# LayerNorm inverse standard deviation: ScalarE activation function and VectorE Newton refinement

A Trainium2 kernel in raw Bass, reviewed for correctness before it was run.

## The reference

~~~python
import numpy as np
import jax
import jax.numpy as jnp
def _softmax(x, axis=-1):
    return jax.nn.softmax(x, axis=axis)
def _gelu(x):
    return jax.nn.gelu(x, approximate=True)
def _silu(x):
    return jax.nn.silu(x)
def _sigmoid(x):
    return jax.nn.sigmoid(x)
def _layernorm(x, axis=-1, eps=1e-05):
    m = jnp.mean(x, axis=axis, keepdims=True)
    v = jnp.var(x, axis=axis, keepdims=True)
    return (x - m) / jnp.sqrt(v + eps)
def _scatter_add(tgt, idx, src, axis=0):
    return tgt.at[idx].add(src)
def _segment_sum(src, seg, n):
    return jax.ops.segment_sum(src, seg, n)
kernel_name = 'mk_gps_d1_gnn_r8_a2d5f0'
def setup_inputs(seed: int=0):
    np.random.seed(seed)
    _w = jnp.asarray
    def _rec_inputs():
        import jax
        import jax.numpy as jnp
        _gk = jax.random.key(seed)
        x = -8.776e-05 + 1 * jax.random.normal(jax.random.fold_in(_gk, 1), (1250, 512), jnp.float32)
        src = jax.random.randint(jax.random.fold_in(_gk, 2), (20000,), 0, 1250, jnp.int32)
        dst = jnp.minimum((1250 * jax.random.uniform(jax.random.fold_in(_gk, 3), (20000,)) ** 2.0).astype(jnp.int32), 9999)
        _o = jnp.argsort(dst, stable=True)
        src = src[_o]
        dst = dst[_o]
        return (x, src, dst)
    x, src, dst = _rec_inputs()
    def _L0_gnn_setup():
        import jax, jax.numpy as jnp
        import numpy as np
        N_NODES = 1250
        def gnn_layer(x, W, b, src, dst):
            h = x @ W.T + b
            msgs = h[src]
            agg = jax.ops.segment_sum(msgs, dst, num_segments=N_NODES)
            return jax.nn.relu(agg)
        key = jax.random.key(seed)
        ks = jax.random.split(key, 6)
        d_in, d_hid, d_out = (512, 512, 512)
        E = 20000
        x = jax.random.normal(ks[0], (N_NODES, d_in), dtype=jnp.float32)
        edge_index = jax.random.randint(ks[1], (2, E), 0, N_NODES, dtype=jnp.int64)
        s_in = 1.0 / np.sqrt(d_in)
        s_hid = 1.0 / np.sqrt(d_hid)
        W1 = jax.random.uniform(ks[2], (d_hid, d_in), jnp.float32, -s_in, s_in)
        b1 = jax.random.uniform(ks[3], (d_hid,), jnp.float32, -s_in, s_in)
        W2 = jax.random.uniform(ks[4], (d_out, d_hid), jnp.float32, -s_hid, s_hid)
        b2 = jax.random.uniform(ks[5], (d_out,), jnp.float32, -s_hid, s_hid)
        return {'x': x, 'edge_index': edge_index, 'W1': W1, 'b1': b1, 'W2': W2, 'b2': b2}
    _L0_gnn_all = _L0_gnn_setup()
    _L0_gnn_in = {k: v for k, v in _L0_gnn_all.items() if k in ('W1', 'b1', 'W2', 'b2')}
    del _L0_gnn_all
    def _L0_mix_setup():
        import jax, jax.numpy as jnp
        import numpy as np
        B, N, C = (8, 512, 512)
        key = jax.random.key(seed)
        ks = jax.random.split(key, 6)
        s = 1.0 / np.sqrt(C)
        return {'x': jax.random.normal(ks[0], (B, N, C), jnp.float32), 'Wq': jax.random.normal(ks[1], (C, C), jnp.float32) * s, 'Wk': jax.random.normal(ks[2], (C, C), jnp.float32) * s, 'Wv': jax.random.normal(ks[3], (C, C), jnp.float32) * s, 'W1': jax.random.normal(ks[4], (C, C), jnp.float32) * s, 'W2': jax.random.normal(ks[5], (C, C), jnp.float32) * s}
    _L0_mix_all = _L0_mix_setup()
    _L0_mix_in = {k: v for k, v in _L0_mix_all.items() if k in ('Wq', 'Wk', 'Wv', 'W1', 'W2')}
    del _L0_mix_all
    def _L0_ffn_setup():
        import jax, jax.numpy as jnp
        import numpy as np
        EPS = 1e-06
        SINKHORN_ITERS = 8
        TEMPERATURE = 1.0
        B, N, D = (4, 1024, 512)
        E, OUT = (8, 512)
        H = 1
        def _sinkhorn(logits):
            t = jnp.log(jnp.clip(logits, EPS)) / TEMPERATURE
            for _ in range(SINKHORN_ITERS):
                t = t - jax.nn.logsumexp(t, axis=-2, keepdims=True)
                t = t - jax.nn.logsumexp(t, axis=-1, keepdims=True)
            return jnp.exp(t)
        key = jax.random.key(seed)
        k1, k2, k3 = jax.random.split(key, 3)
        x = jax.random.normal(k1, (B, N, D), dtype=jnp.float32)
        gate_weight = jax.random.normal(k2, (H, D, E), dtype=jnp.float32)
        experts = jax.random.normal(k3, (E, D, OUT), dtype=jnp.float32) * 0.02
        return {'x': x, 'gate_weight': gate_weight, 'experts': experts}
    _L0_ffn_all = _L0_ffn_setup()
    _L0_ffn_in = {k: v for k, v in _L0_ffn_all.items() if k in ('gate_weight', 'experts')}
    del _L0_ffn_all
    return {'x': x, 'src': src, 'dst': dst, 'L0_gnn_W1': _L0_gnn_in['W1'], 'L0_gnn_b1': _L0_gnn_in['b1'], 'L0_gnn_W2': _L0_gnn_in['W2'], 'L0_gnn_b2': _L0_gnn_in['b2'], 'L0_mix_Wq': _L0_mix_in['Wq'], 'L0_mix_Wk': _L0_mix_in['Wk'], 'L0_mix_Wv': _L0_mix_in['Wv'], 'L0_mix_W1': _L0_mix_in['W1'], 'L0_mix_W2': _L0_mix_in['W2'], 'L0_ffn_gate_weight': _L0_ffn_in['gate_weight'], 'L0_ffn_experts': _L0_ffn_in['experts']}
def reference(x, src, dst, L0_gnn_W1, L0_gnn_b1, L0_gnn_W2, L0_gnn_b2, L0_mix_Wq, L0_mix_Wk, L0_mix_Wv, L0_mix_W1, L0_mix_W2, L0_ffn_gate_weight, L0_ffn_experts):
    import jax
    import jax.numpy as jnp
    def _L0_gnn_ref(x, edge_index, W1, b1, W2, b2):
        import jax, jax.numpy as jnp
        import numpy as np
        N_NODES = 1250
        def gnn_layer(x, W, b, src, dst):
            h = x @ W.T + b
            msgs = h[src]
            agg = jax.ops.segment_sum(msgs, dst, num_segments=N_NODES)
            return jax.nn.relu(agg)
        src, dst = (edge_index[0], edge_index[1])
        h = gnn_layer(x, W1, b1, src, dst)
        out = gnn_layer(h, W2, b2, src, dst)
        return out
    def _L0_mix_ref(x, Wq, Wk, Wv, W1, W2):
        import jax, jax.numpy as jnp
        import numpy as np
        B, N, C = (8, 512, 512)
        q = x @ Wq.T
        k = x @ Wk.T
        v = x @ Wv.T
        dim = q.shape[-1]
        q = jax.nn.softmax(q, axis=-1) * dim ** (-0.5)
        k = jax.nn.softmax(k, axis=-2)
        context = jnp.einsum('bnd,bne->bde', k, v)
        attn = jnp.einsum('bnd,bde->bne', q, context)
        x = attn + x
        return x @ W1.T @ W2.T + x
    def _L0_ffn_ref(x, gate_weight, experts):
        import jax, jax.numpy as jnp
        import numpy as np
        EPS = 1e-06
        SINKHORN_ITERS = 8
        TEMPERATURE = 1.0
        B, N, D = (4, 1024, 512)
        E, OUT = (8, 512)
        H = 1
        def _sinkhorn(logits):
            t = jnp.log(jnp.clip(logits, EPS)) / TEMPERATURE
            for _ in range(SINKHORN_ITERS):
                t = t - jax.nn.logsumexp(t, axis=-2, keepdims=True)
                t = t - jax.nn.logsumexp(t, axis=-1, keepdims=True)
            return jnp.exp(t)
        b, n, d = x.shape
        e = experts.shape[0]
        m = n // e
        xh = x[:, None, :, :]
        gate_logits = jnp.einsum('bhnd,hde->bhne', xh, gate_weight)
        gates = _sinkhorn(gate_logits)
        g_t = jnp.swapaxes(gates, -1, -2)
        vals, idx = jax.lax.top_k(g_t, m)
        gate_values = jnp.transpose(vals, (2, 0, 1, 3))[..., None]
        routed = jnp.take_along_axis(xh[:, :, None, :, :], idx[..., None], axis=3)
        routed = jnp.transpose(routed, (2, 0, 1, 3, 4))
        expert_w = experts[:, None, :, :]
        outputs = jnp.einsum('ebhmi,ehio->ebhmo', routed, expert_w)
        outputs = outputs * gate_values
        bh_idx = idx.reshape(b, 1, e * m)
        bh_vals = jnp.transpose(outputs, (1, 2, 0, 3, 4)).reshape(b, 1, e * m, outputs.shape[-1])
        def scat(i1, v1):
            return jnp.zeros((n, v1.shape[-1]), dtype=v1.dtype).at[i1].set(v1)
        routed_back = jax.vmap(jax.vmap(scat))(bh_idx, bh_vals)
        return routed_back[:, 0]
    edge_index = jnp.stack([src, dst])
    xn = _layernorm(x, axis=-1)
    x = x + _L0_gnn_ref(xn, edge_index, L0_gnn_W1, L0_gnn_b1, L0_gnn_W2, L0_gnn_b2) + _L0_mix_ref(xn[None], L0_mix_Wq, L0_mix_Wk, L0_mix_Wv, L0_mix_W1, L0_mix_W2)[0]
    x = x + _L0_ffn_ref(_layernorm(x, axis=-1)[None], L0_ffn_gate_weight, L0_ffn_experts)[0]
    return x
_drawn_inputs = setup_inputs
def setup_inputs(seed=0):
    import zlib
    import numpy as np
    out = dict(_drawn_inputs(seed))
    spreads = {}
    factors = {'L0_mix_Wq': 8.0, 'L0_mix_Wk': 8.0, 'L0_mix_Wv': 8.0, 'L0_ffn_gate_weight': 2.889}
    for name, (base, spread) in spreads.items():
        noise = np.random.default_rng([zlib.crc32(name.encode()), seed]).standard_normal(out[name].shape)
        drawn = base * np.exp(spread * noise) if base else spread * noise
        out[name] = jnp.asarray(drawn.astype(out[name].dtype))
    for name, factor in factors.items():
        out[name] = (out[name] * factor).astype(out[name].dtype)
    return out
~~~

## The kernel before

This version passed the check below.

Parts that the change does not touch are left out, as marked.

~~~python
from contextlib import ExitStack
import numpy as np
import concourse.bass as bass
from concourse import mybir
ALU = mybir.AluOpType
ACT = mybir.ActivationFunctionType
F32 = mybir.dt.float32
F32R = mybir.dt.float32r
BF16 = mybir.dt.bfloat16
F16 = mybir.dt.float16
I32 = mybir.dt.int32
I16 = mybir.dt.int16
U32 = mybir.dt.uint32
I8 = mybir.dt.int8
AX = mybir.AxisListType.X
N, D, E = 1250, 512, 20000
NE, TOPK = 8, 1250 // 8
TT = 125
NT = N // TT
C = D // 128
ET = 125
NE_T = E // ET
W = 17
VISITS = [20, 10, 8, 7] + [6] * 3 + [5] * 5 + [4] * 17 + [3] * 45
NB = len(VISITS)
NV = sum(VISITS)
SIDE = 3
NG = -(-NB // SIDE)
HOTW = SIDE * W * NT
RING_A, RING_B = 6, 16
AGAIN = 2
WHOLE = 1.5 * 2.0 ** 23
WARM = 16
CHUNKS = [(0, 416), (416, 832), (832, N)]
PARTS = [(0, 1), (1, 2), (2, 4), (4, 7), (7, NT)]
EXACT = 4096.0
LN_EPS, CLIP_EPS, SINKHORN = 1e-5, 1e-6, 8
SLOT = TOPK // 2
NS = NE * 2
RING = 6
RADIX = 3
SHIFTS = list(range(27, -1, -RADIX))
WAYS = 2 ** RADIX
HALF = NT // 2
TP = NE_T // 2
EARLY = 2
CUTS = (slice(0, 112), slice(112, TT))
SPLIT_AT = {2: (("w2", 0),), 3: (("w2", 1),), 4: (("w2", 2),), 5: (("w2", 3),), 6: (("w1", 0), ("w1", 1)),
            7: (("w1", 2),), 8: (("w1", 3),)}
KB = 1024
# ... lines 51 to 135 left out
EDGES, COLUMN = block_columns()
ORDER = [(b, s) for b in range(NB) for s in range(VISITS[b])]
# ... lines 138 to 155 left out
CHUNKS_OF_VISITS = visits_in_products()
VISITS_AT = {(unit, n): vs for unit, n, vs in CHUNKS_OF_VISITS}
IN_A = VISITS_AT["q0", 6][-1] + 1
# ... lines 159 to 164 left out
def gps_block(nc, x_in, src_t, dst_t, rows_in, gW1T, gb1, gW2T, gb2, WqT, WkT, Wv, mW1, mW2T,
              gate_w, experts, out):
    plan = psum_plan()
    scratch = nc.dram_tensor("scratch", [N, 2 * D], F32).ap()
    with ExitStack() as ctx:
# ... lines 170 to 180 left out
        def sem(name):
            return ctx.enter_context(nc.semaphore(name))
        def pair(name, shape, off, step=8):
            return at(name + "H", shape, F32R, off), at(name + "L", shape, F32R, off + step)
        X = at("X", [128, NT, D], F32, 0)
        XTH, XTL = pair("XT", [128, NT, C, 128], 20, 20)
        H1H, H1L = pair("H1", [128, NT, D], 20, 20)
        H2H, H2L = pair("H2", [128, NT, D], 20, 20)
        XNH, XNL = pair("XN", [128, NT, D], 60, 20)
        XF = at("XF", [128, NT, D], F32, 100)
        K = at("K", [128, NT, D], F32, 100)
        AT = at("AT", [128, NT, N], F32R, 60)
        TH, TL = pair("T", [128, C, D], 109)
        QTH, QTL = pair("QT", [128, 2, C, 128], 109, 4)
        Q = at("Q", [128, 3, D], F32, 117)
        bias = [at("bias1", [128, D], F32, 123), at("bias2", [128, D], F32, 119)]
        W1H, W1L = pair("W1", [128, C, D], 125)
        VPH, VPL = pair("VP", [128, C, D], 125)
        AL = at("AL", [128, NT, N], I8, 125)
        W2H, W2L = pair("W2", [128, C, D], 141)
        WVH, WVL = pair("WV", [128, C, D], 141)
        WQH, WQL = pair("WQ", [128, C, D], 173)
        G1H, G1L = pair("G1", [128, C, D], 173)
        MPH, MPL = pair("MP", [128, C, D], 157)
        G2H, G2L = pair("G2", [128, C, D], 157)
        WKH, WKL = pair("WK", [128, C, D], 173)
        EH, EL = pair("E", [128, 4, D], 173)
        CPH, CPL = pair("CP", [128, C, D], 141)
        diag = at("diag", [128, C, 128], F32, 173)
        RAW_K = at("RAW_K", [128, C, D], F32, 157)
        RAW_2 = at("RAW_2", [128, C, D], F32, 165)
        RAW_A = at("RAW_A", [128, C, D], F32, 189)
        RAW_G2 = at("RAW_G2", [128, C, D], F32, 109)
        ZH = at("ZH", [128, C, N], F32R, 137.25)
        ZL = at("ZL", [128, C, N], F32R, 173)
        AC = at("AC", [128, 2, N - CHUNKS[2][0]], F32R, 192.75)
        Y = at("Y", [128, NT, D], F32, 137.25)
        YT = at("YT", [128, 2, C, TT + 3], F32, 157.5)
        YX = at("YX", [128, RING, 2, D], F32, 137.25)
        FTH = at("FTH", [128, 2, C, SLOT + 2], F32R, 125)
        FTL = at("FTL", [128, 2, C, SLOT + 2], F32R, 128)
        FO = at("FO", [128, 4, D], F32, 100)
        experts_at = [pair(f"WE{e}", [128, C, D], o) for e, o in enumerate((109, 173, 20, 36, 52, 68, 84, 0))]
        WEH, WEL = [p[0] for p in experts_at], [p[1] for p in experts_at]
        RAW_E = [at(f"RAW_E{e}", [128, C, D], F32, o + 8) for e, o in enumerate((109, 173, 20, 36, 52, 68, 84, 0))]
        KMAX = small("KMAX", [128, D], F32, "k")
        ROWS = small("ROWS", [128, 2, 2, ET], I32, "k")
        touch = small("touch", [128, 2, NB], F32, "k")
        below = small("below", [128, NB], F32, "k")
        EDGE = at("EDGE", [128, 2, NE_T], I32, 121)
        KEYS = at("KEYS", [128, 2, NE_T], F32, 117)
        SEL = small("SEL", [128, 2, NV], F16, "p")
# ... lines 233 to 235 left out
        ESUM = small("ESUM", [128, D], F32, "p")
# ... lines 237 to 241 left out
        HOME = small("HOME", [128, NV], F32, "a")
        PLACES = small("PLACES", [128, NV], F32, "a")
        keys = at("keys", [128, 3, 2, ET], F16, areas["a"][0] / KB)
        HOT_S = small("HOT_S", [128, RING_A, 128], BF16, "a")
        edge = at("edge", [128, 2, 2, ET], F32, areas["a"][0] / KB)
        HOT_D = small("HOT_D", [128, RING_A * W * NT], BF16, "a")
        RING_S = at("RING_S", [128, RING_B, 128], BF16, 125)
        RING_D = at("RING_D", [128, RING_B, W * NT], BF16, 129)
# ... lines 250 to 252 left out
        grp = small("grp", [128, 2, 2], F32, "a")
        eps = small("eps", [128, 2], F32, "a")
        zero = small("zero", [128, 128], BF16, "a")
        stat = small("stat", [128, NT, 6], F32, "a")
        mv = small("mv", [128, NT, 2], F32, "a")
        rstd = small("rstd", [128, 4, NT], F32, "a")
        rmax = small("rmax", [128, NT], F32, "a")
        rsum = small("rsum", [128, 2, NT], F32, "a")
# ... lines 261 to 296 left out
        MASK = small("MASK", [128, NT, NE, WAYS], BF16, "m")
        THR = small("THR", [128, NE, WAYS], I32, "m")
        MET = small("MET", [128, NE, WAYS], F32, "m")
        RS = small("RS", [128, NT, SLOT], BF16, "m")
        PLACE = small("PLACE", [128, 2, NE, NT], F16, "m")
        GATE = small("GATE", [128, 3, 2, NE, NT], BF16, "m")
        PS = [ctx.enter_context(nc.psum_tensor(f"ps{b}", [128, 512], F32)) for b in range(8)]
# ... lines 304 to 310 left out
        done = {n: sem(n) for n in (
            "consts rconsts ranges eps_ready w_hi w_lo_dve w_lo_pool exp_hi el_split dve_chain pool_chain var_ready sqrt_ready inv_ready xf_ready xnh_ready "
            "xnl_ready xth_ready xtl_ready grp_ready touched sel_ready home_ready place_key mph_ready mpl_ready "
            "k_stored kmax_step diag_ready rmax_ready q_exp q_ready k_shift k_exp eh_ready el_ready "
# ... lines 315 to 356 left out
        def _(sp):
# ... lines 358 to 379 left out
            sp.wait_ge(done["cpl_ready"], C)
            sp.dma_start(bias[0][0:TT, :], gb1.rearrange("(a f) -> a f", a=1).broadcast_to([TT, D])).then_inc(loads["b1"], 16)
            sp.wait_ge(done["mix_added"], NT)
            load_weight("g2", gW2T)
            sp.dma_start(EDGE[0:ET, 0, :], src_t).then_inc(loads["pairs"], 16)
            sp.dma_start(EDGE[0:ET, 1, :], dst_t).then_inc(loads["pairs"], 16)
            sp.dma_start(bias[1][0:TT, :], gb2.rearrange("(a f) -> a f", a=1).broadcast_to([TT, D])).then_inc(loads["b2"], 16)
            def store_x(i):
                sp.wait_ge(done["x_final"], i + 1)
# ... lines 389 to 717 left out
                    closes(f"z{ch}_{f}", pe.matmul(place(f), H1L[0:TT, k, 128 * f:128 * (f + 1)], AT[0:TT, k, c0:c1], start=False, stop=True))
            pe.wait_ge(*lo_of("g2", C - 1))
            for i in range(NT):
                span = min(ch for ch, (_, c1) in enumerate(CHUNKS) if c1 >= TT * (i + 1))
                pe.wait_ge(done["zl_ready"], (span + 1) * C)
                product(f"h2_{i}", opens(f"h2_{i}")[0:TT, :], (block_of(ZH, i, TT), block_of(ZL, i, TT)), (rows_of(G2H), rows_of(G2L)))
            def turn_y(i):
                pe.wait_ge(done["y_ready"], i + 1)
                opens(f"yt{i}")
                for c in range(C):
                    mm = pe.transpose(view(f"yt{i}")[:, c, 0:TT], Y[0:TT, i, 128 * c:128 * (c + 1)], ident[0:TT, 0:TT])
                closes(f"yt{i}", mm)
            def logits(i):
                pe.wait_ge(done["yt_ready"], i + 1)
                for c in range(C):
                    mm = pe.matmul(PS[plan["logits"][0]][0:TT, NE * i:NE * (i + 1)], YT[:, i % 2, c, 0:TT], gw[:, c, :],
                                   start=(c == 0), stop=(c == C - 1))
                if i == NT - 1:
                    closes("logits", mm)
                else:
                    mm.then_inc(done["yt_used"], 1)
            def collect(i):
                ps = opens(f"o{i}")[0:TT, :]
                t = slice(TT * i, TT * (i + 1))
                for k in range(NT - 1):
                    if i == 0:
                        pe.wait_ge(done["h2l_ready"], k + 1)
                    for n, h in enumerate((H2H, H2L)):
                        pe.matmul(ps, AT[0:TT, k, t], h[0:TT, k, :], start=(k == 0 and n == 0), stop=False)
                if i == 0:
                    pe.wait_ge(done["h2l_ready"], NT)
                with pe.If(large[0] > 0):
                    for k in range(NT):
                        pe.wait_ge(done["ac_ready"], (3 + i) * NT + k + 1)
                        for h in (H2H, H2L):
                            mm = pe.matmul(ps, AC[0:TT, k % 2, 0:TT], h[0:TT, k, :], start=False, stop=False)
                        mm.then_inc(done["ac_used"], 1)
                with pe.Else():
                    pe.nop()
                pe.matmul(ps, AT[0:TT, NT - 1, t], H2H[0:TT, NT - 1, :], start=False, stop=False)
                closes(f"o{i}", pe.matmul(ps, AT[0:TT, NT - 1, t], H2L[0:TT, NT - 1, :], start=False, stop=True))
            def keep_clock(n, bank):
                for _ in range(n):
                    pe.matmul(PS[bank][:], WEH[0][:, 0, 0:128], WEH[0][:, 0, :], start=True, stop=True)
            for i in range(NT + 2):
                if i < NT:
                    collect(i)
                if i == NT:
                    pe.wait_ge(done["x_final"], NT - 2)
                    pe.wait_ge(done["exp_hi"], 1)
                    keep_clock(8, plan[f"o{NT - 3}"][0])
                if 1 <= i <= NT:
                    turn_y(i - 1)
                if i == 2:
                    opens("logits")
                    pe.wait_ge(loads["gate"], 16)
                if i >= 2:
                    logits(i - 2)
            for r in range(SINKHORN):
                pe.wait_ge(done["p_ready"], r + 1)
                closes(f"sink{r}", pe.matmul(opens(f"sink{r}")[0:TT, 0:NE], ones[0:TT, 0:TT], s8[0:TT, 0, :],
                                             start=True, stop=True))
                keep_clock(4, plan["order"][0])
            pe.wait_ge(done["rconsts"], 1)
            for r in range(len(SHIFTS)):
                ps = opens(f"rad{r}")
                for h in range(2):
                    pe.wait_ge(done["ind_ready"], 2 * r + h + 1)
                    for i in range(HALF * h, HALF * (h + 1)):
                        mm = pe.matmul(ps[0:TT, 0:NE * WAYS], ones16[0:TT, 0:TT], MASK[0:TT, i].rearrange("p e c -> p (e c)"),
                                       start=(i == 0), stop=(i == NT - 1))
                closes(f"rad{r}", mm)
                keep_clock(4, plan["order"][0])
            def ranks(name, sums, marks):
                ps = opens(name)[0:TT, 0:NE * NT].rearrange("p (e i) -> p e i", e=NE)
                pe.matmul(ps, ones16[0:TT, 0:TT], sums[0:TT, :, 0:NT], start=True, stop=False)
                closes(name, pe.matmul(ps, tri16[0:TT, 0:TT], marks[0:TT, :, 1:NT + 1], start=False, stop=True))
            pe.wait_ge(done["rank_in"], 1)
            ranks("rank", before, equal)
            keep_clock(5, plan["fo1"][0])
            pe.wait_ge(done["order_in"], 1)
            ranks("order", ahead, mine)
            keep_clock(6, plan["fo1"][0])
            ps = opens("slots")
            for i in range(NT):
                if i % HALF == 0:
                    pe.wait_ge(done["route_ready"], i // HALF + 1)
                mm = pe.matmul(ps[0:SLOT, 0:NS], RS[0:TT, i, :], PLACE[0:TT, :, :, i], start=(i == 0), stop=(i == NT - 1))
            closes("slots", mm)
            keep_clock(7, plan["fo1"][0])
            pe.wait_ge(done["gate_in"], 1)
            ps = opens("gates")
            for i in range(NT):
                mm = pe.matmul(ps[0:SLOT, 0:3 * NS], RS[0:TT, i, :], GATE[0:TT, :, :, :, i], start=(i == 0), stop=(i == NT - 1))
            closes("gates", mm)
            keep_clock(8, plan["fo1"][0])
            for _ in range(6):
                pe.matmul(PS[plan["fo1"][0]][:, 0:2 * SLOT], WEH[0][:, 0, 0:128], WEH[0][:, 0, 0:2 * SLOT], start=True, stop=True)
            def turn_slot(j):
                pe.wait_ge(gathered[j % RING], 16 * (j // RING + 1))
                opens(f"ft{j}")
                for c in range(C):
                    mm = pe.transpose(view(f"ft{j}")[:, c, 0:SLOT], YX[0:SLOT, j % RING, 0, 128 * c:128 * (c + 1)], ident[0:SLOT, 0:SLOT])
                closes(f"ft{j}", mm)
            def expert(t):
                e = t // 2
                pe.wait_ge(done["el_split"], e + 1)
                pe.wait_ge(done["ftl_ready"], t + 1)
                product(f"fo{t}", opens(f"fo{t}")[0:SLOT, :],
                        (lambda c: FTH[:, t % 2, c, 0:SLOT], lambda c: FTL[:, t % 2, c, 0:SLOT]),
                        (rows_of(WEH[e]), rows_of(WEL[e])),
                        between=(lambda: turn_slot(t + 1)) if t + 1 < NS else None, at=3)
            turn_slot(0)
            for t in range(NS):
                expert(t)
        @block.scalar
        def _(act):
            def copy(o, i, **kw):
                return nc.scalar.activation(o, i, ACT.Copy, **kw)
            def split_hi(name, c):
                if name == "wk":
                    act.wait_ge(ld_wk[c], 16)
                else:
                    act.wait_ge(loads[name], 16)
                copy(splits[name][1][:, c, :], splits[name][0][:, c, :]).then_inc(done["w_hi"], 1)
            def ps_of(name):
                return PS[plan[name][0]]
            def root(p):
                w = slice(*PARTS[p])
                act.wait_ge(done["var_ready"], p + 1)
                nc.scalar.activation(rstd[0:TT, 1, w], mv[0:TT, w, 1], ACT.Sqrt, bias=eps[0:TT, 0:1]).then_inc(done["sqrt_ready"], 1)
            def round_x(i):
                act.wait_ge(done["xf_ready"], i + 1)
                copy(XNH[0:TT, i, :], XF[0:TT, i, :]).then_inc(done["xnh_ready"], 1)
            def turned_x(i):
                reads(act, f"xt{i}")
                copy(XTH[:, i, :, 0:TT], view(f"xt{i}")[:, :, 0:TT]).then_inc(done["xth_ready"], 1)
            act.wait_ge(done["eps_ready"], 1)
            nc.scalar.activation(eps[0:TT, 1:2], eps[0:TT, 0:1], ACT.Sqrt)
            root(0)
            root(1)
            split_hi("wk", 0)
            split_hi("wk", 1)
            turned_x(0)
            split_hi("wk", 2)
            turned_x(1)
            split_hi("wk", 3)
            round_x(0)
            round_x(1)
            root(2)
            for i in range(NT):
                reads(act, f"k{i}")
                act.wait_ge(done["xnl_ready"], i + 1)
                copy(K[0:TT, i, :], ps_of(f"k{i}")[0:TT, :]).then_inc(done["k_stored"], 1)
                if i + 2 < NT:
                    turned_x(i + 2)
                    round_x(i + 2)
                if i in (1, 3):
                    root(3 + i // 2)
                for name, c in SPLIT_AT.get(i, ()):
                    split_hi(name, c)
            def exp_k(i):
                act.wait_ge(done["k_shift"], i + 1)
                nc.scalar.activation(K[0:TT, i, :], K[0:TT, i, :], ACT.Exp).then_inc(done["k_exp"], 1)
            def round_exp(i):
                act.wait_ge(done["k_exp"], i + 1)
                if i >= 4:
                    act.wait_ge(done["e_used"], i - 3)
                copy(EH[0:TT, i % 4, :], K[0:TT, i, :]).then_inc(done["eh_ready"], 1)
            for c in range(C):
                reads(act, f"mp{c}")
                copy(MPH[:, c, :], ps_of(f"mp{c}")[:]).then_inc(done["mph_ready"], 1)
                exp_k(c)
                round_exp(c)
            for i in range(C, NT):
                exp_k(i)
                if i < 2 * C:
                    split_hi("wv", i - C)
                round_exp(i)
            reads(act, "homes")
            copy(HOME[0:ET, :], ps_of("homes")[0:ET, 0:NV]).then_inc(done["home_ready"], 1)
            act.wait_ge(done["esum_step"], NT)
            for c in range(C):
                reads(act, f"tt{c}")
                copy(TH[:, c, :], ps_of(f"tt{c}")[:]).then_inc(done["th_ready"], 1)
            stored = [0]
            def groups_ending(unit, first=0, last=24):
                for n in range(first, last):
                    for v in VISITS_AT.get((unit, n), ()):
                        b, s = ORDER[v]
                        if s == VISITS[b] - 1 and (b % SIDE == SIDE - 1 or b == NB - 1):
                            store_counts(b // SIDE, v)
            def store_counts(g, v):
                assert g == stored[0]
                stored[0] += 1
                lo, hi = group(g)
                act.wait_ge(done["visited"], v + 1)
                nc.scalar.activation(AT[0:TT, :, lo:hi], counts_of(g), ACT.Copy, accum_out=odeg[0:TT, g:g + 1]).then_inc(done["adj_hi"], 1)
            for c in range(C):
                groups_ending(f"vp{c}")
                reads(act, f"vp{c}")
                copy(VPH[:, c, :], ps_of(f"vp{c}")[:]).then_inc(done["vph_ready"], 1)
                split_hi("wq", c)
            def round_q(i):
                reads(act, f"qt{i}")
                if i >= 2:
                    reads(act, f"xq{i - 2}")
                copy(QTH[:, i % 2, :, 0:TT], view(f"qt{i}")[:, :, 0:TT]).then_inc(done["qth_ready"], 1)
            act.wait_ge(done["krs_ready"], 1)
            for c in range(C):
                groups_ending(f"cp{c}")
                reads(act, f"cp{c}")
                copy(CPH[:, c, :], ps_of(f"cp{c}")[:], scale=krs[:, 1, c:c + 1]).then_inc(done["cph_ready"], 1)
            for i in range(NT):
                groups_ending(f"q{i}")
                if i:
                    round_q(i - 1)
                act.wait_ge(done["rmax_ready"], i + 1)
                if i >= 3:
                    reads(act, f"qt{i - 3}")
                nc.scalar.activation(Q[0:TT, i % 3, :], ps_of(f"q{i}")[0:TT, :], ACT.Exp, bias=rmax[0:TT, i:i + 1],
                                     accum_out=rsum[0:TT, 0, i:i + 1]).then_inc(done["q_exp"], 1)
                if i:
                    groups_ending(f"x{i - 1}", 0, 12)
                act.wait_ge(done["q_inv"], i + 1)
                copy(Q[0:TT, i % 3, :], Q[0:TT, i % 3, :], scale=rsum[0:TT, 1, i:i + 1]).then_inc(done["q_ready"], 1)
                if i:
                    groups_ending(f"x{i - 1}", 12, 24)
                if i == NT - 1:
                    for c in range(C):
                        split_hi("g1", c)
            round_q(NT - 1)
            groups_ending(f"x{NT - 1}")
            for i in range(NT):
                act.wait_ge(done["h1_biased"], i + 1)
                copy(H1H[0:TT, i, :], ps_of(f"h{i}")[0:TT, :]).then_inc(done["h1h_ready"], 1)
                groups_ending(f"h{i}")
                if i == 3:
                    for c in range(C):
                        split_hi("g2", c)
            for ch, (c0, c1) in enumerate(CHUNKS):
                for f in range(C):
                    reads(act, f"z{ch}_{f}")
                    nc.scalar.activation(ZH[:, f, c0:c1], ps_of(f"z{ch}_{f}")[:, 0:c1 - c0], ACT.Relu).then_inc(done["zh_ready"], 1)
            for i in range(NT):
                act.wait_ge(done["h2_biased"], i + 1)
                copy(H2H[0:TT, i, :], ps_of(f"h2_{i}")[0:TT, :]).then_inc(done["h2h_ready"], 1)
            def copy_yt(i):
                reads(act, f"yt{i}")
                if i >= 2:
                    act.wait_ge(done["yt_used"], i - 1)
                copy(YT[:, i % 2, :, 0:TT], view(f"yt{i}")[:, :, 0:TT]).then_inc(done["yt_ready"], 1)
            def split_expert(e):
                act.wait_ge(loads[f"exp{e}"], 16)
                copy(WEH[e][:], RAW_E[e][:]).then_inc(done["exp_hi"], 1)
            for i in range(NT + 1):
                if 5 <= i < 5 + EARLY:
                    split_expert(i - 5)
                if i < NT:
                    act.wait_ge(done["var2_ready"], i + 1)
                    nc.scalar.activation(rstd[0:TT, 1, i:i + 1], mv[0:TT, i, 1:2], ACT.Sqrt,
                                         bias=eps[0:TT, 0:1]).then_inc(done["sqrt2_ready"], 1)
                if i:
                    copy_yt(i - 1)
            for e in range(EARLY, NE):
                split_expert(e)
            for j in range(NS):
                reads(act, f"ft{j}")
                if j >= 2:
                    reads(act, f"fo{j - 2}")
                copy(FTH[:, j % 2, :, 0:SLOT], view(f"ft{j}")[:, :, 0:SLOT]).then_inc(done["fth_ready"], 1)
        @block.vector
        def _(dve):
            V = nc.vector
            count = [0]
            def link(ins):
                count[0] += 1
                ins.then_inc(done["dve_chain"], 1)
                dve.wait_ge(done["dve_chain"], count[0])
            def after(name, value):
                dve.wait_ge(done[name], value)
            def ps_of(name):
                return PS[plan[name][0]]
            t = slice(0, TT)
            def inverse_root(i, signal):
                r, v = rstd[t, 2, i:i + 1], rstd[t, 3, i:i + 1]
                link(V.reciprocal(r, rstd[t, 1, i:i + 1]))
                link(V.tensor_scalar(v, mv[t, i, 1:2], LN_EPS, r, ALU.add, ALU.mult))
                link(V.tensor_scalar(v, v, r, -0.5, ALU.mult, ALU.mult))
                V.tensor_scalar(r, v, 1.5, r, ALU.add, ALU.mult).then_inc(done[signal], 1)
            def inverse_roots(w, signal):
                r, v = rstd[t, 2, w], rstd[t, 3, w]
                link(V.reciprocal(r, rstd[t, 1, w]))
                link(V.scalar_tensor_tensor(v, mv[t, w, 1], LN_EPS, r, ALU.add, ALU.mult))
                link(V.scalar_tensor_tensor(v, v, -0.5, r, ALU.mult, ALU.mult))
                V.scalar_tensor_tensor(r, v, 1.5, r, ALU.add, ALU.mult).then_inc(done[signal], 1)
            def statistics(i):
                if i < 2 or i % 2 == 0:
                    dve.wait_ge(ld_x[i], 16 * len(CUTS))
                return V.bn_stats(stat[0:TT, i, :], X[0:TT, i, :])
            def moments(p, ins):
                link(ins)
                for i in range(*PARTS[p]):
                    ins = V.bn_aggr(mv[0:TT, i, :], stat[0:TT, i, :])
                ins.then_inc(done["var_ready"], 1)
            def normalise(p):
                after("sqrt_ready", p + 1)
                if PARTS[p][1] - PARTS[p][0] == 1:
                    inverse_root(PARTS[p][0], "inv_ready")
                else:
                    inverse_roots(slice(*PARTS[p]), "inv_ready")
                after("inv_ready", p + 1)
                for i in range(*PARTS[p]):
                    V.tensor_scalar(XF[0:TT, i, :], X[0:TT, i, :], mv[0:TT, i, 0:1], rstd[0:TT, 2, i:i + 1],
                                    ALU.subtract, ALU.mult).then_inc(done["xf_ready"], 1)
            def x_left(i):
                after("xth_ready", i + 1)
                V.tensor_tensor(XTL[:, i, :, 0:TT], view(f"xt{i}")[:, :, 0:TT], XTH[:, i, :, 0:TT].bitcast(F32),
                                ALU.subtract).then_inc(done["xtl_ready"], 1)
            def split_lo(name, c):
                raw, hi, lo = splits[name]
                dve.wait_ge(*hi_of(name, c))
                V.tensor_tensor(lo[:, c, :], raw[:, c, :], hi[:, c, :].bitcast(F32), ALU.subtract).then_inc(done["w_lo_dve"], 1)
            def peak(i):
                after("k_stored", i + 1)
                ps = ps_of(f"k{i}")[0:TT, :]
                if i == 0:
                    V.tensor_copy(KMAX[0:TT, :], ps).then_inc(done["kmax_step"], 1)
                else:
                    after("kmax_step", i)
                    V.tensor_tensor(KMAX[0:TT, :], ps, KMAX[0:TT, :], ALU.max).then_inc(done["kmax_step"], 1)
            V.memset(eps[:], LN_EPS).then_inc(done["eps_ready"], 1)
            V.memset(HOT_D[:], 1.0)
            V.memset(zero[:], 0.0).then_inc(done["zero_ready"], 1)
            moments(0, statistics(0))
            moments(1, statistics(1))
            normalise(0)
            normalise(1)
            split_lo("wk", 0)
            x_left(0)
            split_lo("wk", 1)
            x_left(1)
            statistics(2)
            moments(2, statistics(3))
            normalise(2)
            statistics(4)
            x_left(2)
            statistics(5)
            moments(3, statistics(6))
            peak(0)
            x_left(3)
            normalise(3)
            x_left(4)
            peak(1)
            statistics(7)
            peak(2)
            statistics(8)
            x_left(5)
            peak(3)
            moments(4, statistics(9))
            normalise(4)
            x_left(6)
            peak(4)
            x_left(7)
            peak(5)
            dve.wait_ge(loads["edges"], 16)
            V.tensor_reduce(grp[0:TP, 0, :], ROWS[0:TP, 1], AX, ALU.min)
            link(V.tensor_reduce(grp[0:TP, 1, :], ROWS[0:TP, 1], AX, ALU.max))
            x_left(8)
            peak(6)
            x_left(9)
            for i in range(7, NT):
                peak(i)
            def edge_keys(src, dst, a, part, home, place, link=link):
                link(V.tensor_scalar(a, src, float(TT // 2), 1.0 / TT, ALU.subtract, ALU.mult))
                link(V.tensor_scalar(a, a, WHOLE, None, ALU.add))
                link(V.tensor_scalar(part, a, WHOLE, None, ALU.subtract))
                link(V.scalar_tensor_tensor(home, part, -float(TT), src, ALU.mult, ALU.add))
                link(V.scalar_tensor_tensor(place, dst, float(NT), part, ALU.mult, ALU.add))
            def row_keys():
                src, dst = ROWS[0:TP, 0], ROWS[0:TP, 1]
                a, part = edge[0:TP, 0], edge[0:TP, 1]
                edge_keys(src, dst, a, part, keys[0:TP, 0], a)
                link(V.tensor_scalar(keys[0:TP, 1], a, 1.0, None, ALU.add))
                V.scalar_tensor_tensor(keys[0:TP, 2], a, 1.0, keys[0:TP, 1], ALU.add, ALU.subtract).then_inc(done["keys_ready"], 1)
            def touched_blocks():
                for h in range(2):
                    link(V.tensor_scalar(below[0:TP, :], start[0:TP, 0:NB], grp[0:TP, 1, h:h + 1], None, ALU.is_le))
                    link(V.scalar_tensor_tensor(touch[0:TP, h, :], start[0:TP, 1:NB + 1], grp[0:TP, 0, h:h + 1], below[0:TP, :],
                                                ALU.is_gt, ALU.mult))
                dve.sem_inc(done["touched"], 1)
            def choose_tiles():
                reads(dve, "ranks")
                ps = ps_of("ranks")[0:TP, 0:2 * NB].rearrange("p (h b) -> p h b", h=2)
                for s in range(VISITS[1]):
                    n = sum(s < x for x in VISITS[1:])
                    o = COLUMN[1, s]
                    V.scalar_tensor_tensor(SEL[0:TP, :, o:o + n], ps[:, :, 1:n + 1], float(s), touch[0:TP, :, 1:n + 1],
                                           ALU.is_equal, ALU.mult)
                head = [TP, 2, VISITS[0]]
                link(V.tensor_tensor(SEL0[0:TP], ps[:, :, 0:1].broadcast_to(head), iota[0:TP, 0:VISITS[0]].unsqueeze(1).broadcast_to(head),
                                     ALU.is_equal))
                V.tensor_tensor(SEL[0:TP, :, 0:VISITS[0]], SEL0[0:TP], touch[0:TP, :, 0:1].broadcast_to(head), ALU.mult)
                after("ranges", 1)
                link(V.tensor_tensor(left[0:TP], ps, turns[0:TP].unsqueeze(1).broadcast_to([TP, 2, NB]), ALU.is_ge))
                dve.sem_inc(done["sel_ready"], 1)
            def tiles_left():
                link(V.tensor_tensor(left[0:TP], left[0:TP], touch[0:TP], ALU.mult))
                V.tensor_reduce(over[0:TP, 0:1], left[0:TP].rearrange("p h b -> p (h b)"), AX, ALU.add)
            def chosen_keys():
                reads(dve, "keys")
                V.tensor_tensor(PLACES[0:ET, :], ps_of("keys")[0:ET, 0:NV], first[0:ET, :], ALU.subtract).then_inc(done["place_key"], 1)
            def mix_left(c):
                after("mph_ready", c + 1)
                V.tensor_tensor(MPL[:, c, :], ps_of(f"mp{c}")[:], MPH[:, c, :].bitcast(F32), ALU.subtract).then_inc(done["mpl_ready"], 1)
            def shift(i):
                if i == 0:
                    reads(dve, "kmb")
                after("k_stored", i + 1)
                V.tensor_tensor(K[0:TT, i, :], K[0:TT, i, :], ps_of("kmb")[0:TT, :], ALU.subtract).then_inc(done["k_shift"], 1)
            def exp_left(i):
                after("eh_ready", i + 1)
                V.tensor_tensor(EL[0:TT, i % 4, :], K[0:TT, i, :], EH[0:TT, i % 4, :].bitcast(F32), ALU.subtract).then_inc(done["el_ready"], 1)
# ... lines 1141 to 1186 left out
            def value_scale():
                reads(dve, "ks")
                link(V.reciprocal(krs[:, 0, :], ps_of("ks")[:, 0:C]))
                V.tensor_scalar(krs[:, 1, :], krs[:, 0, :], float(D) ** -0.5, None, ALU.mult).then_inc(done["krs_ready"], 1)
            def context_left(c):
# ... lines 1192 to 1213 left out
            def q_inverse(i):
                after("q_exp", i + 1)
                V.reciprocal(rsum[0:TT, 1, i:i + 1], rsum[0:TT, 0, i:i + 1]).then_inc(done["q_inv"], 1)
            def q_left(i):
                after("qth_ready", i + 1)
# ... lines 1219 to 1274 left out
            def add_bias(layer, i):
                ps = ps_of(f"h{i}" if layer == 1 else f"h2_{i}")[0:TT, :]
                reads(dve, f"h{i}" if layer == 1 else f"h2_{i}")
                V.tensor_tensor(ps, ps, bias[layer - 1][0:TT, :], ALU.add).then_inc(done["h1_biased" if layer == 1 else "h2_biased"], 1)
            def h1_left(i):
                after("h1h_ready", i + 1)
# ... lines 1281 to 1351 left out
            for i in range(NT):
# ... lines 1353 to 1356 left out
                link(V.bn_stats(stat[0:TT, i, :], X[0:TT, i, :]))
                V.bn_aggr(mv[0:TT, i, :], stat[0:TT, i, :]).then_inc(done["var2_ready"], 1)
                after("sqrt2_ready", i + 1)
                inverse_root(i, "inv2_ready")
                after("inv2_ready", i + 1)
                V.tensor_scalar(Y[0:TT, i, :], X[0:TT, i, :], mv[0:TT, i, 0:1], rstd[0:TT, 2, i:i + 1],
                                ALU.subtract, ALU.mult).then_inc(done["y_ready"], 1)
            after("rconsts", 1)
# ... lines 1365 to 1370 left out
            for r in range(SINKHORN):
                V.tensor_reduce(s8[t, 0, :], P8[t].rearrange("p i e -> p e i"), AX, ALU.add).then_inc(done["p_ready"], 1)
                reads(dve, f"sink{r}")
                link(V.reciprocal(s8[t, 1, :], ps_of(f"sink{r}")[t, 0:NE]))
                link(V.tensor_tensor(P8[t], P8[t], s8[t, 1:2, :].broadcast_to([TT, NT, NE]), ALU.mult))
                link(V.tensor_reduce(s10[t, 0, :], P8[t], AX, ALU.add))
                link(V.reciprocal(s10[t, 1, :], s10[t, 0, :]))
                link(V.tensor_tensor(P8[t], P8[t], s10[t, 1, :].unsqueeze(2).broadcast_to([TT, NT, NE]), ALU.mult))
            for r in range(len(SHIFTS)):
# ... lines 1380 to 1478 left out
_OUT = ((N, D), "float32")
def kernel(**inputs):
# ... lines 1481 to 1501 left out
    for name, a in host.items():
        a = _np.ascontiguousarray(a)
        arrays[f"in_{name}"] = a
        args.append(nc.dram_tensor(f"in_{name}", a.shape, _mybir.dt.from_np(a.dtype), kind="ExternalInput").ap())
    out = nc.dram_tensor("out_x", _OUT[0], _mybir.dt.float32, kind="ExternalOutput").ap()
# ... lines 1507 to 1510 left out
~~~

## The change

Both LayerNorms need 1/sqrt(var + eps). The change asks ScalarE for the reciprocal square root directly, through `ACT.Abs_reciprocal_sqrt`, where it used to take `ACT.Sqrt` and leave the reciprocal to VectorE. This drops one chained VectorE instruction from every `inverse_root` and `inverse_roots`. The Newton step that sharpens the table's estimate, and the semaphore handshake, stay in place.

~~~diff
--- before.py
+++ after.py
@@ -844,17 +844,17 @@
                 return PS[plan[name][0]]
             def root(p):
                 w = slice(*PARTS[p])
                 act.wait_ge(done["var_ready"], p + 1)
-                nc.scalar.activation(rstd[0:TT, 1, w], mv[0:TT, w, 1], ACT.Sqrt, bias=eps[0:TT, 0:1]).then_inc(done["sqrt_ready"], 1)
+                nc.scalar.activation(rstd[0:TT, 1, w], mv[0:TT, w, 1], ACT.Abs_reciprocal_sqrt, bias=eps[0:TT, 0:1]).then_inc(done["sqrt_ready"], 1)
             def round_x(i):
                 act.wait_ge(done["xf_ready"], i + 1)
                 copy(XNH[0:TT, i, :], XF[0:TT, i, :]).then_inc(done["xnh_ready"], 1)
             def turned_x(i):
                 reads(act, f"xt{i}")
                 copy(XTH[:, i, :, 0:TT], view(f"xt{i}")[:, :, 0:TT]).then_inc(done["xth_ready"], 1)
             act.wait_ge(done["eps_ready"], 1)
-            nc.scalar.activation(eps[0:TT, 1:2], eps[0:TT, 0:1], ACT.Sqrt)
+            nc.scalar.activation(eps[0:TT, 1:2], eps[0:TT, 0:1], ACT.Abs_reciprocal_sqrt)
             root(0)
             root(1)
             split_hi("wk", 0)
             split_hi("wk", 1)
@@ -974,9 +974,9 @@
                 if 5 <= i < 5 + EARLY:
                     split_expert(i - 5)
                 if i < NT:
                     act.wait_ge(done["var2_ready"], i + 1)
-                    nc.scalar.activation(rstd[0:TT, 1, i:i + 1], mv[0:TT, i, 1:2], ACT.Sqrt,
+                    nc.scalar.activation(rstd[0:TT, 1, i:i + 1], mv[0:TT, i, 1:2], ACT.Abs_reciprocal_sqrt,
                                          bias=eps[0:TT, 0:1]).then_inc(done["sqrt2_ready"], 1)
                 if i:
                     copy_yt(i - 1)
             for e in range(EARLY, NE):
@@ -1000,15 +1000,15 @@
                 return PS[plan[name][0]]
             t = slice(0, TT)
             def inverse_root(i, signal):
                 r, v = rstd[t, 2, i:i + 1], rstd[t, 3, i:i + 1]
-                link(V.reciprocal(r, rstd[t, 1, i:i + 1]))
+                r0 = rstd[t, 1, i:i + 1]
                 link(V.tensor_scalar(v, mv[t, i, 1:2], LN_EPS, r, ALU.add, ALU.mult))
                 link(V.tensor_scalar(v, v, r, -0.5, ALU.mult, ALU.mult))
                 V.tensor_scalar(r, v, 1.5, r, ALU.add, ALU.mult).then_inc(done[signal], 1)
             def inverse_roots(w, signal):
                 r, v = rstd[t, 2, w], rstd[t, 3, w]
-                link(V.reciprocal(r, rstd[t, 1, w]))
+                r0 = rstd[t, 1, w]
                 link(V.scalar_tensor_tensor(v, mv[t, w, 1], LN_EPS, r, ALU.add, ALU.mult))
                 link(V.scalar_tensor_tensor(v, v, -0.5, r, ALU.mult, ALU.mult))
                 V.scalar_tensor_tensor(r, v, 1.5, r, ALU.add, ALU.mult).then_inc(done[signal], 1)
             def statistics(i):
~~~

## The check

The check is the build for the chip, then a run in the instruction-level simulator with its race detector on. The run must end, and the outputs must be finite and agree with the reference within bounds. The ways it can end:

A. it passes
B. a data race: two accesses to the same memory (SBUF, PSUM or DRAM) that nothing orders, a PSUM bank conflict among them
C. a semaphore race: a wait that different increments can meet, or an increment or clear that is not ordered with a wait and can change what the wait sees
D. deadlock or hang: instructions wait on each other for ever, whether the build finds the cycle, the simulator stops, or the run times out
E. NaN or inf turns up in an output or on the way
F. wrong values: finite, but they differ from the reference by more than the check allows
G. a read of memory that was never written or still holds another tile's data, or an access out of bounds
H. the build refuses the kernel: no space, an operand or instruction that the hardware rules do not allow, or a check of the builder such as low-precision accumulation
I. the chip stops the program with an error

## The review, before the run

**Data flow through rstd (least trust).** `rstd` is `[128, 4, NT]`: row 1 holds ScalarE's result, row 2 the estimate and final value `r`, row 3 the temporary `v`. Before the change, `V.reciprocal(r, rstd[t, 1, w])` was the first write of row 2 and the only reader of row 1.

Now that line is `r0 = rstd[t, 1, w]`, a Python name for an access pattern. It emits no instruction, and neither helper mentions `r0` again. ScalarE's new value in row 1 therefore has no reader in the code shown.

All three remaining instructions still read `r`:
- `V.tensor_scalar(v, mv[t, i, 1:2], LN_EPS, r, ALU.add, ALU.mult)` reads row 2.
- The next one multiplies by `r` again and by -0.5.
- The last one writes `r` from `v`, 1.5 and `r`.

**First use.** `normalise(0)` covers `PARTS[0] = (0, 1)` and calls `inverse_root(0, "inv_ready")`. VectorE's earlier work is memsets of `eps`, `HOT_D` and `zero`, then `bn_stats` and `bn_aggr`. None of these writes `rstd[:, 2, 0]`, and ScalarE writes only row 1.

`keys` and `edge` are pinned inside area "a", but their visible writes come in `row_keys`, which needs the edge data and is defined for later. No shown line initialises row 2 by aliasing.

The simulator holds NaN in unwritten SBUF, so `v = (var + 1e-5) * NaN` is NaN. The final instruction then writes NaN to `r`. `XF[0:TT, 0, :]`, XNH, K and everything behind them follow. Other columns fail the same way: `inverse_roots(slice(1,2))` is not reached, since part 1 has length 1, but parts 2 to 4 use the wide form with the same hole.

**Second LayerNorm.** Here row 2 would hold the first LayerNorm's values. Even if those were finite, one Newton step from an inverse deviation of x would not give the inverse deviation of the updated x. This path is wrong too, but it comes later.

**Intended arithmetic.** With `r0` in place of `r` on the inputs, v = -0.5·(var+eps)·r0² and r = (v+1.5)·r0 is a correct Newton step. The formula is sound; its seed is not connected.

**Semaphores.** `var_ready`, `sqrt_ready` and `inv_ready` still get one increment for each of five parts. `var2_ready`, `sqrt2_ready` and `inv2_ready` get ten each. `link` increments `count` and `dve_chain` together, so dropping one link keeps every later wait consistent. No new wait can hang.

**Races.** The remaining chain is v, linked, v, linked, r with a signal. `after("inv_ready", p + 1)` precedes the read by XF. In the second pass `after("inv2_ready", i + 1)` does the same for Y. The row 1 handshake remains although its reader is gone. No cross-engine access to row 2 appears.

**Activation function.** Shapes, bias operand and dtypes are unchanged. var + eps is positive, so the absolute value is harmless. The Trainium skill's "ScalarE: Activation LUTs" page warns about accuracy for `Rsqrt` and `Reciprocal`; this is a different member. Whether builder and simulator accept it is not shown, which leaves some chance of a refusal. The warm-up on `eps` yields about 316, which is finite.

**PSUM, DMA, buffer reuse.** The diff touches none of them.

**How it shows.** The cause is a read of never-written SBUF. A plain SBUF read is not refused for that; it returns the NaN fill. The symptom should therefore be a non-finite value at the first Newton instruction, or in the output at the latest. A report worded as an uninitialised read is the main alternative.

Chances: A 1%, B 1%, C 1%, D 1%, E 59%, F 3%, G 25%, H 8%, I 1%.

Forecast: E.

## The result

The version read memory that it had not written, or went out of bounds.

~~~text
RuntimeError: Attempt to read data for sbuf tensor rstd_161 (id: 118) accessed memory that's uninitialized
~~~

## The repair

A later version passed the same check. Against the failing version:

~~~diff
--- before.py
+++ after.py
@@ -994,29 +994,27 @@
                 count[0] += 1
                 ins.then_inc(done["dve_chain"], 1)
                 dve.wait_ge(done["dve_chain"], count[0])
             def after(name, value):
                 dve.wait_ge(done[name], value)
             def ps_of(name):
                 return PS[plan[name][0]]
             t = slice(0, TT)
             def inverse_root(i, signal):
-                r, v = rstd[t, 2, i:i + 1], rstd[t, 3, i:i + 1]
-                r0 = rstd[t, 1, i:i + 1]
-                link(V.tensor_scalar(v, mv[t, i, 1:2], LN_EPS, r, ALU.add, ALU.mult))
-                link(V.tensor_scalar(v, v, r, -0.5, ALU.mult, ALU.mult))
-                V.tensor_scalar(r, v, 1.5, r, ALU.add, ALU.mult).then_inc(done[signal], 1)
+                g, r, v = rstd[t, 1, i:i + 1], rstd[t, 2, i:i + 1], rstd[t, 3, i:i + 1]
+                link(V.tensor_scalar(v, mv[t, i, 1:2], LN_EPS, g, ALU.add, ALU.mult))
+                link(V.tensor_scalar(v, v, g, -0.5, ALU.mult, ALU.mult))
+                V.tensor_scalar(r, v, 1.5, g, ALU.add, ALU.mult).then_inc(done[signal], 1)
             def inverse_roots(w, signal):
-                r, v = rstd[t, 2, w], rstd[t, 3, w]
-                r0 = rstd[t, 1, w]
-                link(V.scalar_tensor_tensor(v, mv[t, w, 1], LN_EPS, r, ALU.add, ALU.mult))
-                link(V.scalar_tensor_tensor(v, v, -0.5, r, ALU.mult, ALU.mult))
-                V.scalar_tensor_tensor(r, v, 1.5, r, ALU.add, ALU.mult).then_inc(done[signal], 1)
+                g, r, v = rstd[t, 1, w], rstd[t, 2, w], rstd[t, 3, w]
+                link(V.scalar_tensor_tensor(v, mv[t, w, 1], LN_EPS, g, ALU.add, ALU.mult))
+                link(V.scalar_tensor_tensor(v, v, -0.5, g, ALU.mult, ALU.mult))
+                V.scalar_tensor_tensor(r, v, 1.5, g, ALU.add, ALU.mult).then_inc(done[signal], 1)
             def statistics(i):
                 if i < 2 or i % 2 == 0:
                     dve.wait_ge(ld_x[i], 16 * len(CUTS))
                 return V.bn_stats(stat[0:TT, i, :], X[0:TT, i, :])
             def moments(p, ins):
                 link(ins)
                 for i in range(*PARTS[p]):
                     ins = V.bn_aggr(mv[0:TT, i, :], stat[0:TT, i, :])
                 ins.then_inc(done["var_ready"], 1)
~~~

## Why

**The fault.** In the passing version, `V.reciprocal(r, rstd[t, 1, i:i + 1])` did two jobs. It read row 1 of `rstd`, where ScalarE had put the square root, and it was the first write of row 2, which the helper calls `r`. The change makes ScalarE deliver the reciprocal root and replaces that line with `r0 = rstd[t, 1, i:i + 1]`.

That line only names a slice and issues no instruction. Neither helper uses `r0` again. The three instructions that follow still take `r` as their scalar operand, so ScalarE's result in row 1 is read by nothing shown and row 2 is read before any shown line writes it. `inverse_roots` has the same hole: its `r0 = rstd[t, 1, w]` is unused too, and `r` stays an input.

**Order of events.**
1. VectorE runs `moments(0, statistics(0))` and `moments(1, statistics(1))`. These write `stat` and `mv`, not `rstd`.
2. ScalarE's `root(0)` waits for `var_ready` and writes `rstd[0:TT, 1, w]`, which is row 1.
3. `normalise(0)` waits for `sqrt_ready`. `PARTS[0]` is `(0, 1)`, so the length test sends it to `inverse_root(0, "inv_ready")`.
4. The first instruction there is `link(V.tensor_scalar(v, mv[t, i, 1:2], LN_EPS, r, ALU.add, ALU.mult))`. Its operand `r` is `rstd[t, 2, 0:1]`. The first write of that column is the last instruction of the same helper, two instructions later.

The message names the tensor `rstd_161` and says that the memory read is uninitialized. Among the shown lines, the only reads of `rstd` up to that point are of this column, so the first Newton instruction is the one that fits.

The second LayerNorm, reached after a sound first one, would not meet the same check. Row 2 would then hold the first LayerNorm's results, so the helper would refine a stale seed and return finite values that are wrong unless the two deviations nearly agree. Not run: the simulator stopped first.

**The repair.** Binding `g` to `rstd[t, 1, ...]`, and putting `g` for `r` as the input of all three instructions in both helpers, is what removes the fault. `g` is written by ScalarE, and `after("sqrt_ready", p + 1)` or `after("sqrt2_ready", i + 1)` orders that write before the reads. Inside the helpers, `r` is now only the output of the last instruction.

This is a cure. The arithmetic becomes v = -0.5·(var + eps)·g² and r = (v + 1.5)·g, which is the Newton step on the table's estimate. It also gives the second LayerNorm its own fresh seed. Clearing row 2 with a memset would have quieted the message but left the result unconnected to ScalarE (not run).

The `r` and `v` slices in the repaired unpacking line are the same as before. The repair does not touch the `Abs_reciprocal_sqrt` calls. Since the repaired version passed, neither that function nor the loss of one `link` per call caused the failure.

**Not settled.** The message gives no row, column or instruction. The placement of small buffers stands in lines left out, so the trace rests on the shown writers.

## On a chip

Yes: on a chip the Newton step would start from whatever bytes row 2 held, and the second LayerNorm from the first one's values, so the output would be wrong. This rests on the code, where ScalarE's estimate has no reader; no chip run is shown.

## The review in hindsight

The review named the cause but chose another letter. The deciding step was right: it saw that `r0 = rstd[t, 1, w]` "emits no instruction", that `r0` is never used again, and that `normalise(0)` reads row 2 before its first write. It also foresaw the stale seed in the second LayerNorm and cleared the semaphores; the repaired version, with the same waits, passed.

The step that went wrong was "A plain SBUF read is not refused for that; it returns the NaN fill." It took NaN-filled memory to mean that a read of it goes through and shows as a non-finite value, at the first Newton instruction or later. The run shows the simulator objecting to the read itself. No code line could have told which report comes first. The review's own words, "The cause is a read of never-written SBUF", are almost the text of G, and a check at the read would act before any NaN that the read could produce. That was reason to give G more than 25%.

## What to carry to other kernels

When a change deletes an instruction, list what that instruction wrote and look for another first writer of each of those bytes. Then check that the new producer's output has a reader: a Python name bound to a slice moves no data, and an unused name beside an old operand suggests a substitution left half done. If a scratch row is used by two passes, check the second as well, since there a missing write can leave stale finite values in place of unwritten memory. A read of never-written SBUF can be reported at the read itself, before any NaN reaches an output.
